# Separate gather table for the first graph, with later zero fill and weight loads at start-up

A Trainium2 kernel in raw Bass, reviewed for correctness before it was run.

## The reference

~~~python
import numpy as np
import jax
import jax.numpy as jnp
def _softmax(x, axis=-1):
    return jax.nn.softmax(x, axis=axis)
def _gelu(x):
    return jax.nn.gelu(x, approximate=True)
def _silu(x):
    return jax.nn.silu(x)
def _sigmoid(x):
    return jax.nn.sigmoid(x)
def _layernorm(x, axis=-1, eps=1e-5):
    m = jnp.mean(x, axis=axis, keepdims=True)
    v = jnp.var(x, axis=axis, keepdims=True)
    return (x - m) / jnp.sqrt(v + eps)
def _scatter_add(tgt, idx, src, axis=0):
    return tgt.at[idx].add(src)
def _segment_sum(src, seg, n):
    return jax.ops.segment_sum(src, seg, n)
kernel_name = 'mk_adj_preln_d2_adj_256_de66d6'
def setup_inputs(seed: int = 0):
    np.random.seed(seed)
    _w = jnp.asarray
    def _rec_inputs():
        import jax
        import jax.numpy as jnp
        _gk = jax.random.key(seed)
        x = -0.0005146 + 1 * jax.random.normal(jax.random.fold_in(_gk, 1), (8, 2048, 256), jnp.float32)
        _w = (1.0 + jnp.arange(2048, dtype=jnp.float32)) ** -0.5
        _w = _w / _w.mean()
        _pij = jnp.clip(0.015625 * _w[:, None] * _w[None, :], 0.0, 1.0)
        _a = jax.random.uniform(jax.random.fold_in(_gk, 2), (8, 2048, 2048)) < _pij
        adj = _a.astype(jnp.int32)
        return x, adj
    x, adj = _rec_inputs()
    def _L0_gnn_setup():
        import jax, jax.numpy as jnp
        import numpy as np
        B, N, C, OUT, S = (4, 2048, 256, 256, 25)
        DENSITY = 0.008
        key = jax.random.key(seed)
        kA, kX, kW = jax.random.split(key, 3)
        A = jax.random.bernoulli(kA, DENSITY, (B, N, N)).astype(jnp.int32)
        X = jax.random.normal(kX, (B, N, C), dtype=jnp.float32)
        W = jax.random.normal(kW, (2 * C, OUT), dtype=jnp.float32) * np.float32(1.0 / np.sqrt(2 * C))
        b = jnp.zeros((OUT,), dtype=jnp.float32)
        return {'A': A, 'X': X, 'W': W, 'b': b}
    _L0_gnn_all = _L0_gnn_setup()
    _L0_gnn_in = {k: v for k, v in _L0_gnn_all.items() if k in ('W', 'b', )}
    del _L0_gnn_all
    def _L1_gnn_setup():
        import jax, jax.numpy as jnp
        import numpy as np
        NEG_BIG = -9000000000000000.0
        ALPHA = 0.2
        key = jax.random.key(seed)
        k1, k2, k3, k4 = jax.random.split(key, 4)
        B, N, Fin, Fout = (8, 2048, 256, 256)
        h = jax.random.normal(k1, (B, N, Fin), dtype=jnp.float32)
        adj = jax.random.randint(k2, (B, N, N), 0, 2, dtype=jnp.int32)
        limW = 1.414 * np.sqrt(6.0 / (Fin + Fout))
        W = jax.random.uniform(k3, (Fin, Fout), jnp.float32, -limW, limW)
        lima = 1.414 * np.sqrt(6.0 / (2 * Fout + 1))
        a = jax.random.uniform(k4, (2 * Fout, 1), jnp.float32, -lima, lima)
        return {'h': h, 'adj': adj, 'W': W, 'a': a}
    _L1_gnn_all = _L1_gnn_setup()
    _L1_gnn_in = {k: v for k, v in _L1_gnn_all.items() if k in ('W', 'a', )}
    del _L1_gnn_all
    return {
        "x": x,
        "adj": adj,
        "L0_gnn_W": _L0_gnn_in["W"],
        "L0_gnn_b": _L0_gnn_in["b"],
        "L1_gnn_W": _L1_gnn_in["W"],
        "L1_gnn_a": _L1_gnn_in["a"],
    }
def reference(x, adj, L0_gnn_W, L0_gnn_b, L1_gnn_W, L1_gnn_a):
    import jax
    import jax.numpy as jnp
    def _L0_gnn_ref(A, X, W, b):
        import jax, jax.numpy as jnp
        import numpy as np
        B, N, C, OUT, S = (4, 2048, 256, 256, 25)
        DENSITY = 0.008
        mask = A != 0
        neg_inf = jnp.float32(-jnp.inf)
        pri = -jnp.arange(N, dtype=jnp.float32)
        scores = jnp.where(mask, pri, neg_inf)
        vals, idx = jax.lax.top_k(scores, S)
        valid = vals > neg_inf
        feats = jax.vmap(lambda x, i: x[i])(X, idx)
        feats = jnp.where(valid[..., None], feats, neg_inf)
        agg = feats.max(axis=2)
        degree = mask.sum(axis=-1)
        agg = jnp.where((degree <= S)[..., None], jnp.maximum(agg, 0.0), agg)
        h = jnp.concatenate([X, agg], axis=-1)
        out = jax.nn.relu(jnp.einsum('bnf,fo->bno', h, W) + b)
        return out
    def _L1_gnn_ref(h, adj, W, a):
        import jax, jax.numpy as jnp
        import numpy as np
        NEG_BIG = -9000000000000000.0
        ALPHA = 0.2
        Fout = W.shape[1]
        wh = jnp.einsum('bni,io->bno', h, W)
        a1 = a[:Fout, 0]
        a2 = a[Fout:, 0]
        s1 = wh @ a1
        s2 = wh @ a2
        e = jax.nn.leaky_relu(s1[:, :, None] + s2[:, None, :], negative_slope=ALPHA)
        e = jnp.where(adj > 0, e, NEG_BIG)
        attention = jax.nn.softmax(e, axis=2)
        h_prime = jnp.einsum('bmn,bno->bmo', attention, wh)
        return h_prime
    h = jnp.maximum(_layernorm(x, axis=-1), 0.0)
    x = x + _L0_gnn_ref(adj, h, L0_gnn_W, L0_gnn_b)
    h = jnp.maximum(_layernorm(x, axis=-1), 0.0)
    x = x + _L1_gnn_ref(h, adj, L1_gnn_W, L1_gnn_a)
    return x
_drawn_inputs = setup_inputs
def setup_inputs(seed=0):
    import zlib
    import numpy as np
    out = dict(_drawn_inputs(seed))
    spreads = {'L0_gnn_b': (0.0, 0.1)}
    factors = {}
    for name, (base, spread) in spreads.items():
        noise = np.random.default_rng([zlib.crc32(name.encode()), seed]).standard_normal(out[name].shape)
        drawn = base * np.exp(spread * noise) if base else spread * noise
        out[name] = jnp.asarray(drawn.astype(out[name].dtype))
    for name, factor in factors.items():
        out[name] = (out[name] * factor).astype(out[name].dtype)
    return out
~~~

## The kernel before

This version passed the check below.

~~~python
from contextlib import ExitStack
import concourse.bass as bass
from concourse import mybir
P = 128
GRAPHS, NODES, CH = 8, 2048, 256
PICKS = 25
TILES_PER_GRAPH = NODES // P
TILES = GRAPHS * TILES_PER_GRAPH
TABLE_ROWS = NODES + 1
TABLE_GRAPHS = 3
ZERO_RUN = (TABLE_GRAPHS - 1) * TABLE_ROWS * CH // P
ROUNDS = (PICKS + 7) // 8
GROUP = 8
GROUPS = NODES // GROUP
TOP = 8 * ROUNDS
NORM_LEAD, UPDATE_LAG, MASK_LAG, ATTEND_LAG, MULTIPLY_LAG, RESULT_LAG = 18, 2, 17, 18, 19, 20
LN_EPS = 1e-5
NEWTON_STEPS = 3
ROOT_PARTS = 2 + 3 * NEWTON_STEPS
NORM_PARTS = ROOT_PARTS + 3
KEY_PARTS = 5 + 2 * ROUNDS
ROOT_GUESS = 0x5F3759DF
LEAKY_SLOPE = 0.2
NEG_BIG = -9e15
CHUNKS = NODES // 512
PHASES = [
    (0, 2, "np", "np"),
    (2, 4, "npu", "npu"),
    (4, 16, "npu", "npu"),
    (16, 18, "npu", "npuo"),
    (18, 20, "npuoca", "npuocam"),
    (20, 22, "npuocamr", "npuocamr"),
    (22, 110, "npuocamr", "npuocamr"),
    (110, 128, "puocamr", "puocamr"),
    (128, 130, "uocamr", "uocamr"),
    (130, 132, "ocamr", "oamr"),
    (132, 144, "oamr", "oamr"),
    (144, 146, "oamr", "amr"),
    (146, 148, "mr", "r"),
]
def run_steps(eng, body):
    for first, end, even, odd in PHASES:
        if end - first == 2:
            body(first, 0, even)
            body(first + 1, 1, odd)
            continue
        with eng.Fori(0, (end - first) // 2) as pair:
            body(pair * 2 + first, 0, even)
            body(pair * 2 + (first + 1), 1, odd)
def wait(eng, sem, count):
    if not isinstance(count, int) or count > 0:
        eng.wait_ge(sem, count)
def hold(eng, sem, count):
    eng.wait_ge(sem, count)
    eng.nop(nofuse=True)
def in_slot(tile, slot):
    return (tile - slot) // 2 + 1
def graph_layers(nc, x, adj, w0, b0, w1, a1, out):
    fp32, bf16 = mybir.dt.float32, mybir.dt.bfloat16
    i32, u32 = mybir.dt.int32, mybir.dt.uint32
    ALU = mybir.AluOpType
    ACT = mybir.ActivationFunctionType
    AX = mybir.AxisListType
    x_rows = x.rearrange("g n c -> (g n) c")
    adj_rows = adj.rearrange("g n m -> (g n) m")
    out_rows = out.rearrange("g n c -> (g n) c")
    table = nc.dram_tensor("table", [TABLE_GRAPHS * TABLE_ROWS, CH], fp32, kind="Internal").ap()
    x1_rows = nc.dram_tensor("x1_rows", [GRAPHS * NODES, CH], fp32, kind="Internal").ap()
    def tile_rows(rows, tile):
        return rows[bass.ds(tile * P, P), :]
    def table_tile(tile):
        graph_slot = tile // TILES_PER_GRAPH % TABLE_GRAPHS
        return table[bass.ds(graph_slot * TABLE_ROWS + tile % TILES_PER_GRAPH * P, P), :]
    with ExitStack() as ctx:
        def sb(name, shape, dt=fp32):
            return ctx.enter_context(nc.sbuf_tensor(name, shape, dt))
        def ps(name, shape, dt=fp32):
            return ctx.enter_context(nc.psum_tensor(name, shape, dt))
        def sem(name):
            return ctx.enter_context(nc.semaphore(name))
        def sem2(name):
            return [sem(f"{name}{i}") for i in range(2)]
        ident = sb("ident", [P, P])
        ident_b = sb("ident_b", [P, P], bf16)
        ones = sb("ones", [P, P])
        byte_w = sb("byte_w", [P, P // GROUP], bf16)
        group_base = sb("group_base", [P, GROUPS])
        group_bits = sb("group_bits", [P, TOP, GROUP], i32)
        group_off = sb("group_off", [P, TOP, GROUP], i32)
        table_base = sb("table_base", [P, 9])
        w0_sb = sb("w0_sb", [P, 4, CH])
        b0_sb = sb("b0_sb", [1, CH])
        w1s = sb("w1s", [P, 2, CH + 1])
        wa = sb("wa", [P, 4])
        w2_bc = sb("w2_bc", [P, 2, P])
        ln_stats = sb("ln_stats", [P, NORM_LEAD, 6])
        ln_mv = sb("ln_mv", [P, NORM_LEAD, 2])
        ln_var = sb("ln_var", [P, NORM_LEAD])
        ln_root = sb("ln_root", [P, NORM_LEAD])
        ln_err = sb("ln_err", [P, NORM_LEAD])
        ln_scale = sb("ln_scale", [P, 2, 2])
        ln_shift = sb("ln_shift", [P, 2, 2])
        first_scale = sb("first_scale", [P, NORM_LEAD])
        first_shift = sb("first_shift", [P, NORM_LEAD])
        x_norm = sb("x_norm", [P, 2, CH])
        h_out = sb("h_out", [P, 2, CH])
        adj_pick = sb("adj_pick", [P, NODES], i32)
        is_nbr = sb("is_nbr", [P, NODES], bf16)
        is_nbr_t = sb("is_nbr_t", [P, TILES_PER_GRAPH, P], bf16)
        group_val = sb("group_val", [P, 2, GROUPS])
        top_val = sb("top_val", [P, TOP])
        top_int = sb("top_int", [P, TOP], i32)
        top_col = sb("top_col", [P, TOP], i32)
        nbr_bits = sb("nbr_bits", [P, TOP, GROUP], i32)
        col_keys = sb("col_keys", [P, TOP, GROUP])
        keys = sb("keys", [P, 2, TOP * GROUP])
        top_keys = sb("top_keys", [P, TOP])
        picks = sb("picks", [P, 2, PICKS], u32)
        rows = sb("rows", [P, 2, PICKS * CH])
        x_upd = sb("x_upd", [P, 2, CH])
        h_upd = sb("h_upd", [P, 2, CH])
        agg = sb("agg", [P, CH])
        ha_t = sb("ha_t", [P, 4, P])
        x1 = sb("x1", [P, 2, CH])
        h2 = sb("h2", [P, CH])
        h2_t = sb("h2_t", [P, 2, P])
        wh = sb("wh", [P, 2 * TILES_PER_GRAPH, CH + 1])
        s1 = sb("s1", [P, 2 * TILES_PER_GRAPH])
        s2 = sb("s2", [P, 2 * NODES])
        adj_att = sb("adj_att", [P, NODES], i32)
        off_mask = sb("off_mask", [P, NODES], bf16)
        s2_cur = sb("s2_cur", [P, NODES])
        row_max = sb("row_max", [P, 1])
        e = sb("e", [P, 2, NODES])
        neg_pre = sb("neg_pre", [P, 1])
        neg_max = sb("neg_max", [P, 2])
        prob_t = sb("prob_t", [P, CHUNKS, 4, P])
        inv_sum = sb("inv_sum", [P, 1])
        x1_att = sb("x1_att", [P, 2, CH])
        result = sb("result", [P, 2, CH])
        zeros = wh[:].rearrange("p t c -> p (t c)")[:, 0:ZERO_RUN]
        first_x = rows[:, 0, 0:NORM_LEAD * CH].rearrange("p (t c) -> p t c", c=CH)
        first_h = rows[:, 1, 0:NORM_LEAD * CH].rearrange("p (t c) -> p t c", c=CH)
        a_bc, a_prod = e[:, 0, 0:2 * CH], e[:, 0, 2 * CH:3 * CH]
        ident_zero = e[:, 1, 0:P]
        group_base_i = adj_att[:, 0:GROUPS]
        table_base_i = adj_att[:, GROUPS:GROUPS + 9]
        update_ps = ps("update_ps", [P, 512])
        y_ps, wh_ps, s2_ps = update_ps[:, 0:CH], update_ps[:, 0:CH + 1], update_ps[:, CH + 128:CH + 256]
        nbr_ps = [ps(f"nbr_ps{i}", [P, 8, P], bf16) for i in range(2)]
        byte_ps = ps("byte_ps", [P, 512])
        pt_ps = [ps(f"pt_ps{i}", [P, 4, P]) for i in range(2)]
        att_ps = ps("att_ps", [P, 512])
        weights_loaded, x_first_loaded = sem("weights_loaded"), [sem(f"x_first_loaded{i}") for i in range(3)]
        pool_made, dve_consts_made, wa_made = sem("pool_made"), sem("dve_consts_made"), sem("wa_made")
        ident_made, first_shift_made = sem("ident_made"), sem("first_shift_made")
        zeros_made, zero_stored = sem("zeros_made"), sem("zero_stored")
        x_norm_loaded, adj_pick_loaded, x_upd_loaded = sem2("x_norm_loaded"), sem("adj_pick_loaded"), sem2("x_upd_loaded")
        h_upd_loaded, adj_att_loaded, x1_att_loaded = sem2("h_upd_loaded"), sem("adj_att_loaded"), sem2("x1_att_loaded")
        rows_loaded = sem2("rows_loaded")
        h_stored, x1_stored, result_stored = sem2("h_stored"), sem2("x1_stored"), sem2("result_stored")
        dve_done = sem("dve_done")
        ln_shift_made, h_made = sem("ln_shift_made"), sem("h_made")
        nbr_made, nbr_ps_made, nbr_t_made, byte_made = sem("nbr_made"), sem("nbr_ps_made"), sem("nbr_t_made"), sem("byte_made")
        vals_made, picks_made = sem("vals_made"), sem("picks_made")
        agg_made, ha_ps_made, ha_t_made, y_made = sem("agg_made"), sem("ha_ps_made"), sem("ha_t_made"), sem("y_made")
        x1_made, h2_made, h2_ps_made, h2_t_made = sem("x1_made"), sem("h2_made"), sem("h2_ps_made"), sem("h2_t_made")
        wh_ps_made, s2_made = sem("wh_ps_made"), sem("s2_made")
        s2_cur_made, mask_made, masked_made = sem("s2_cur_made"), sem("mask_made"), sem("masked_made")
        pre_made, neg_max_made, prob_made = sem("pre_made"), sem("neg_max_made"), sem("prob_made")
        pt_ps_made, pt_made, att_made = sem("pt_ps_made"), sem("pt_made"), sem("att_made")
        result_made = sem("result_made")
        block = ctx.enter_context(nc.Block())
        @block.sync
        def _(sp):
            third = NORM_LEAD // 3
            for i, loaded in enumerate(x_first_loaded):
                sp.dma_start(first_x[:, i * third:(i + 1) * third, :],
                             x_rows[i * third * P:(i + 1) * third * P, :].rearrange("(t p) c -> p t c", p=P)
                             ).then_inc(loaded, 16)
            sp.dma_start(adj_pick[:], tile_rows(adj_rows, 0)).then_inc(adj_pick_loaded, 16)
            sp.dma_start(w1s[:, :, 0:CH], w1.rearrange("(k p) o -> p k o", p=P)).then_inc(weights_loaded, 16)
            sp.dma_start(a_bc, a1.rearrange("n a -> a n").broadcast_to([P, 2 * CH])).then_inc(weights_loaded, 16)
            sp.dma_start(w0_sb[:], w0.rearrange("(k p) o -> p k o", p=P)).then_inc(weights_loaded, 16)
            sp.dma_start(b0_sb[:], b0.rearrange("(a n) -> a n", a=1)).then_inc(weights_loaded, 16)
            def store_first():
                sp.wait_ge(zeros_made, 1)
                sp.dma_start(table[NODES:TABLE_ROWS, :], zeros[0:1, 0:CH]).then_inc(zero_stored, 16)
                others = table[TABLE_ROWS:TABLE_GRAPHS * TABLE_ROWS, :].rearrange("r c -> (r c)")
                sp.dma_start(others.rearrange("(p f) -> p f", p=P), zeros).then_inc(zero_stored, 16)
                for tile in range(NORM_LEAD):
                    if tile == TILES_PER_GRAPH:
                        sp.wait_ge(zero_stored, 32)
                        for stored in h_stored:
                            sp.wait_ge(stored, TILES_PER_GRAPH // 2 * 16)
                    sp.wait_ge(h_made, tile + 1)
                    sp.dma_start(table_tile(tile), first_h[:, tile, :]).then_inc(h_stored[tile % 2], 16)
            def step(k, slot, stages):
                nrm, upd, mask, mul = k + NORM_LEAD, k - UPDATE_LAG, k - MASK_LAG, k - MULTIPLY_LAG
                if "p" in stages and not (isinstance(k, int) and k == 0):
                    sp.wait_ge(nbr_made, k)
                    sp.dma_start(adj_pick[:], tile_rows(adj_rows, k)).then_inc(adj_pick_loaded, 16)
                if "o" in stages:
                    wait(sp, mask_made, mask)
                    sp.dma_start(adj_att[:], tile_rows(adj_rows, mask)).then_inc(adj_att_loaded, 16)
                if "u" in stages:
                    wait(sp, x1_made, upd - 1)
                    sp.dma_start(x_upd[:, slot, :], tile_rows(x_rows, upd)).then_inc(x_upd_loaded[slot], 16)
                    wait(sp, ha_ps_made, upd - 1)
                    wait(sp, h_stored[slot], in_slot(upd, slot) * 16)
                    sp.dma_start(h_upd[:, slot, :], table_tile(upd)).then_inc(h_upd_loaded[slot], 16)
                if "n" in stages:
                    wait(sp, h_made, nrm - 1)
                    sp.dma_start(x_norm[:, slot, :], tile_rows(x_rows, nrm)).then_inc(x_norm_loaded[slot], 16)
                if "m" in stages:
                    wait(sp, result_made, mul - 1)
                    wait(sp, x1_stored[1 - slot], in_slot(mul, 1 - slot) * 16)
                    sp.dma_start(x1_att[:, 1 - slot, :], tile_rows(x1_rows, mul)).then_inc(x1_att_loaded[1 - slot], 16)
                if isinstance(k, int) and k == 0:
                    store_first()
            run_steps(sp, step)
            for stored in (*h_stored, *x1_stored, *result_stored):
                sp.wait_ge(stored, TILES // 2 * 16)
            sp.wait_ge(zero_stored, 32)
        @block.gpsimd
        def _(pool):
            pool.memset(ident_zero, 0.0).then_inc(pool_made, 1)
            pool.memset(ones[:], 1.0).then_inc(pool_made, 1)
            pool.memset(byte_w[:], 0.0).then_inc(pool_made, 1)
            pool.iota(group_base_i, [[-GROUPS, GROUPS]], base=GROUPS * GROUPS, channel_multiplier=0).then_inc(pool_made, 1)
            pool.iota(table_base_i, [[0, 3], [TABLE_ROWS, TABLE_GRAPHS]], base=NODES,
                      channel_multiplier=0).then_inc(pool_made, 1)
            pool.iota(group_off[:], [[0, TOP], [1, GROUP]], base=0, channel_multiplier=0).then_inc(pool_made, 1)
            for o in range(GROUP):
                pool.memset(group_bits[:, :, o:o + 1], 1 << (GROUP - 1 - o)).then_inc(pool_made, 1)
            pool.wait_ge(pool_made, 14)
            pool.affine_select(out=ident[:], in_=ident_zero, compare_op=ALU.not_equal, fill=1.0, base=0,
                               pattern=[[-1, P]], channel_multiplier=1).then_inc(pool_made, 1)
            for o in range(GROUP):
                pool.affine_select(out=byte_w[:], in_=byte_w[:], compare_op=ALU.not_equal,
                                   fill=float(1 << (GROUP - 1 - o)), base=-o,
                                   pattern=[[-GROUP, P // GROUP]], channel_multiplier=1).then_inc(pool_made, 1)
                pool.wait_ge(pool_made, 16 + o)
            pool.memset(zeros, 0.0).then_inc(zeros_made, 1)
            pool.wait_ge(zero_stored, 32)
            def step(k, slot, stages):
                if "p" in stages:
                    graph = k // TILES_PER_GRAPH
                    for stored in h_stored:
                        pool.wait_ge(stored, (graph + 1) * (TILES_PER_GRAPH // 2 * 16))
                    if isinstance(k, int) and k == 0:
                        pool.wait_ge(h_made, NORM_LEAD)
                    if isinstance(k, int) and k == 1:
                        for stored in h_stored:
                            pool.wait_ge(stored, NORM_LEAD // 2 * 16)
                    wait(pool, agg_made, k - 1)
                    hold(pool, picks_made, k + 1)
                    for i in range(PICKS):
                        pool.indirect_dma_start(
                            out=rows[:, slot, i * CH:(i + 1) * CH], out_offset=None, in_=table,
                            in_offset=bass.IndirectOffsetOnAxis(ap=picks[:, slot, i:i + 1], axis=0),
                        ).then_inc(rows_loaded[slot], 16)
            run_steps(pool, step)
        @block.vector
        def _(dve):
            dones = [0]
            def done(instruction):
                instruction.then_inc(dve_done, 1)
                dones[0] += 1
                return dones[0]
            def after(count):
                dve.wait_ge(dve_done, count)
            def restart():
                after(dones[0])
                dve.sem_clear(dve_done)
                dones[0] = 0
            def norm_root(part, scale, columns):
                var, root, err = ln_var[:, columns], ln_root[:, columns], ln_err[:, columns]
                if part == 0:
                    return dve.tensor_scalar(var, ln_mv[:, columns, 1], LN_EPS, None, ALU.add)
                if part == 1:
                    return dve.tensor_scalar(root.bitcast(i32), var.bitcast(i32), -0.5, float(ROOT_GUESS),
                                             ALU.mult, ALU.add)
                if part % 3 == 2:
                    return dve.tensor_tensor(err, root, root, ALU.mult)
                if part % 3 == 0:
                    return dve.scalar_tensor_tensor(err, err, -0.5, var, ALU.mult, ALU.mult)
                return dve.scalar_tensor_tensor(scale if part == ROOT_PARTS - 1 else root, err, 1.5, root,
                                                ALU.add, ALU.mult)
            for tile in range(NORM_LEAD):
                if tile % (NORM_LEAD // 3) == 0:
                    dve.wait_ge(x_first_loaded[tile // (NORM_LEAD // 3)], 16)
                last = dve.bn_stats(ln_stats[:, tile, :], first_x[:, tile, :])
            done(last)
            dve.wait_ge(pool_made, 23)
            dve.tensor_copy(group_base[:], group_base_i).then_inc(dve_consts_made, 1)
            dve.tensor_copy(table_base[:], table_base_i).then_inc(dve_consts_made, 1)
            dve.tensor_copy(ident_b[:], ident[:]).then_inc(dve_consts_made, 1)
            dve.wait_ge(dve_consts_made, 3)
            restart()
            def first_norm():
                for tile in range(NORM_LEAD):
                    last = dve.bn_aggr(ln_mv[:, tile, :], ln_stats[:, tile, :])
                after(done(last))
                for part in range(ROOT_PARTS):
                    after(done(norm_root(part, first_scale[:], slice(0, NORM_LEAD))))
                dve.scalar_tensor_tensor(first_shift[:], ln_mv[:, :, 0], -1.0, first_scale[:], ALU.mult,
                                         ALU.mult).then_inc(first_shift_made, 1)
            def weight_constants():
                dve.wait_ge(weights_loaded, 64)
                for half in range(2):
                    for k in range(2):
                        n = 2 * half + k
                        after(done(dve.tensor_tensor(a_prod, w1s[:, k, 0:CH], a_bc[:, half * CH:(half + 1) * CH], ALU.mult)))
                        after(done(dve.tensor_reduce(out=wa[:, n:n + 1], in_=a_prod, axis=AX.X, op=ALU.add)))
                for k in range(2):
                    dve.tensor_copy(w1s[:, k, CH:CH + 1], wa[:, k:k + 1]).then_inc(dve_consts_made, 1)
                    dve.tensor_scalar(w2_bc[:, k, :], ones[:], wa[:, 2 + k:3 + k], None,
                                      ALU.mult).then_inc(dve_consts_made, 1)
                dve.wait_ge(zero_stored, 32)
                dve.memset(wh[:, :, CH:CH + 1], 1.0).then_inc(dve_consts_made, 1)
                dve.wait_ge(dve_consts_made, 8)
            def step(k, slot, stages):
                nrm, upd, mask = k + NORM_LEAD, k - UPDATE_LAG, k - MASK_LAG
                att, res = k - ATTEND_LAG, k - RESULT_LAG
                if "p" in stages:
                    wait(dve, nbr_ps_made, k * 2)
                    dve.wait_ge(adj_pick_loaded, (k + 1) * 16)
                    dve.tensor_scalar(is_nbr[:], adj_pick[:], 0, None, ALU.not_equal).then_inc(nbr_made, 1)
                if isinstance(k, int) and k == 0:
                    first_norm()
                def maximum(part):
                    quarter = slice(part * CH // 4, (part + 1) * CH // 4)
                    return dve.tensor_reduce(
                        out=agg[:, quarter], in_=rows[:, slot, :].rearrange("p (k c) -> p c k", c=CH)[:, quarter, :],
                        axis=AX.X, op=ALU.max)
                def group_round(part):
                    n = part // 2
                    eight, now, then = top_val[:, 8 * n:8 * n + 8], group_val[:, n % 2, :], group_val[:, 1 - n % 2, :]
                    if part % 2 == 0:
                        return done(dve.max(eight, now))
                    return done(dve.match_replace(then, eight, now, 0.0))
                def make_mask():
                    dve.wait_ge(adj_att_loaded, (mask + 1) * 16)
                    wait(dve, masked_made, mask)
                    dve.tensor_scalar(off_mask[:], adj_att[:], 0, NEG_BIG, ALU.is_le,
                                      ALU.mult).then_inc(mask_made, 1)
                if "u" in stages:
                    dve.wait_ge(rows_loaded[slot], in_slot(upd, slot) * (PICKS * 16))
                    wait(dve, ha_ps_made, upd)
                    for part in range(3):
                        maximum(part)
                    maximum(3).then_inc(agg_made, 1)
                if "p" in stages:
                    dve.wait_ge(byte_made, k + 1)
                    based = done(dve.scalar_tensor_tensor(group_val[:, 1, :], byte_ps[:, 0:GROUPS], 0.0, group_base[:],
                                                          ALU.is_gt, ALU.mult))
                if "p" in stages:
                    after(based)
                    dve.tensor_tensor(group_val[:, 0, :], group_val[:, 1, :], byte_ps[:, 0:GROUPS],
                                      ALU.add).then_inc(vals_made, 1)
                if "a" in stages:
                    dve.wait_ge(mask_made, att + 1)
                    wait(dve, pt_ps_made, (att - 1) * CHUNKS)
                    if "c" in stages:
                        dve.wait_ge(s2_cur_made, att + 1)
                    dve.nop(nofuse=True)
                    dve.tensor_tensor_reduce(out=e[:, slot, :], in0=s2_cur[:], in1=off_mask[:], scale=1.0,
                                             scalar=-3.0e38, op0=ALU.add, op1=ALU.max,
                                             accum_out=row_max[:]).then_inc(masked_made, 1)
                if "p" in stages:
                    hold(dve, vals_made, k + 1)
                    grouped = group_round(0)
                if "o" in stages:
                    make_mask()
                if "p" in stages:
                    after(grouped)
                    grouped = group_round(1)
                if "a" in stages:
                    dve.wait_ge(masked_made, att + 1)
                    pre = done(dve.tensor_scalar(neg_pre[:], row_max[:], s1[:, bass.ds(att % (2 * TILES_PER_GRAPH), 1)],
                                                 -1.0, ALU.add, ALU.mult))
                if "r" in stages:
                    dve.wait_ge(att_made, res + 1)
                    inv = done(dve.reciprocal(inv_sum[:], att_ps[:, CH:CH + 1]))
                if "p" in stages:
                    after(grouped)
                    grouped = group_round(2)
                if "n" in stages:
                    dve.wait_ge(x_norm_loaded[slot], in_slot(nrm - NORM_LEAD, slot) * 16)
                    wait(dve, h_made, nrm - 1)
                    stats = done(dve.bn_stats(ln_stats[:, 0, :], x_norm[:, slot, :]))
                if "p" in stages:
                    after(grouped)
                    grouped = group_round(3)
                if "r" in stages:
                    dve.wait_ge(x1_att_loaded[slot], in_slot(res, slot) * 16)
                    wait(dve, result_stored[slot], (in_slot(res, slot) - 1) * 16)
                    after(inv)
                    dve.scalar_tensor_tensor(result[:, slot, :], att_ps[:, 0:CH], inv_sum[:], x1_att[:, slot, :],
                                             ALU.mult, ALU.add).then_inc(result_made, 1)
                if "p" in stages:
                    for part in range(4, 2 * ROUNDS - 1):
                        after(grouped)
                        grouped = group_round(part)
                if "u" in stages:
                    dve.wait_ge(y_made, upd + 1)
                    dve.wait_ge(x_upd_loaded[slot], in_slot(upd, slot) * 16)
                    wait(dve, x1_stored[slot], (in_slot(upd, slot) - 1) * 16)
                    dve.scalar_tensor_tensor(x1[:, slot, :], y_ps, 0.0, x_upd[:, slot, :], ALU.max,
                                             ALU.add).then_inc(x1_made, 1)
                    wait(dve, h2_made, upd - 1)
                def leaky():
                    dve.wait_ge(pre_made, att + 1)
                    dve.scalar_tensor_tensor(e[:, slot, :], e[:, slot, :], LEAKY_SLOPE, e[:, slot, :], ALU.mult, ALU.max)
                    wait(dve, prob_made, att - 1)
                    after(pre)
                    dve.scalar_tensor_tensor(neg_max[:, slot:slot + 1], neg_pre[:], LEAKY_SLOPE, neg_pre[:], ALU.mult,
                                             ALU.min).then_inc(neg_max_made, 1)
                c = slice(0 if "n" in stages else 1, 2 if "u" in stages else 1)
                last_norm = last_key = 0
                def norm_part(part):
                    if part == 0:
                        if "u" not in stages:
                            return stats
                        dve.wait_ge(x1_made, upd + 1)
                        return done(dve.bn_stats(ln_stats[:, 1, :], x1[:, slot, :]))
                    after(last_norm)
                    if part == 1:
                        if "n" in stages:
                            last = dve.bn_aggr(ln_mv[:, 0, :], ln_stats[:, 0, :])
                        if "u" in stages:
                            last = dve.bn_aggr(ln_mv[:, 1, :], ln_stats[:, 1, :])
                        return done(last)
                    if part < NORM_PARTS - 1:
                        return done(norm_root(part - 2, ln_scale[:, slot, c], c))
                    dve.scalar_tensor_tensor(ln_shift[:, slot, c], ln_mv[:, c, 0], -1.0, ln_scale[:, slot, c],
                                             ALU.mult, ALU.mult).then_inc(ln_shift_made, 1)
                def key_part(part):
                    wide = [P, TOP, GROUP]
                    after(last_key)
                    if part == 0:
                        return done(dve.tensor_copy(top_int[:], top_val[:]))
                    if part == 1:
                        return done(dve.tensor_scalar(top_col[:], top_int[:], 8, 3, ALU.logical_shift_right,
                                                      ALU.logical_shift_left))
                    if part == 2:
                        return done(dve.tensor_tensor(nbr_bits[:], top_int[:].unsqueeze(2).broadcast_to(wide),
                                                      group_bits[:], ALU.bitwise_and))
                    if part == 3:
                        return done(dve.tensor_tensor(col_keys[:], top_col[:].unsqueeze(2).broadcast_to(wide),
                                                      group_off[:], ALU.subtract))
                    if part == 4:
                        return done(dve.scalar_tensor_tensor(
                            keys[:, 0, :], nbr_bits[:].rearrange("p t o -> p (t o)"), 0,
                            col_keys[:].rearrange("p t o -> p (t o)"), ALU.not_equal, ALU.mult))
                    if part < KEY_PARTS - 1:
                        n = (part - 5) // 2
                        eight, now, then = top_keys[:, 8 * n:8 * n + 8], keys[:, n % 2, :], keys[:, 1 - n % 2, :]
                        if part % 2 == 1:
                            return done(dve.max(eight, now))
                        return done(dve.match_replace(then, eight, now, 0.0))
                    dve.tensor_scalar(picks[:, slot, :], top_keys[:, 0:PICKS], -1.0,
                                      table_base[:, bass.ds(k // TILES_PER_GRAPH, 1)], ALU.mult,
                                      ALU.add).then_inc(picks_made, 1)
                if "p" in stages:
                    last_key = grouped
                for part in range(max(NORM_PARTS, KEY_PARTS)):
                    if part < KEY_PARTS and "p" in stages:
                        last_key = key_part(part)
                    if part < NORM_PARTS and ("n" in stages or "u" in stages):
                        last_norm = norm_part(part)
                    if part == 0 and "a" in stages:
                        leaky()
                if isinstance(k, int) and k == 0:
                    weight_constants()
                restart()
            run_steps(dve, step)
        @block.scalar
        def _(act):
            def first_tiles():
                act.wait_ge(first_shift_made, 1)
                for tile in range(NORM_LEAD):
                    act.activation(first_h[:, tile, :], first_x[:, tile, :], ACT.Relu,
                                   bias=first_shift[:, tile:tile + 1],
                                   scale=first_scale[:, tile:tile + 1]).then_inc(h_made, 1)
            def step(k, slot, stages):
                nrm, upd, att = k + NORM_LEAD, k - UPDATE_LAG, k - ATTEND_LAG
                mul, res = k - MULTIPLY_LAG, k - RESULT_LAG
                if "p" in stages:
                    for half in range(2):
                        act.wait_ge(nbr_ps_made, k * 2 + half + 1)
                        if half == 0:
                            wait(act, byte_made, k)
                        act.activation(is_nbr_t[:, 8 * half:8 * half + 8, :], nbr_ps[half][:],
                                       ACT.Copy).then_inc(nbr_t_made, 1)
                if isinstance(k, int) and k == 0:
                    first_tiles()
                if "c" in stages:
                    graph = att // TILES_PER_GRAPH
                    act.wait_ge(s2_made, (graph + 1) * TILES_PER_GRAPH)
                    wait(act, masked_made, att)
                    act.activation(s2_cur[:], s2[:, bass.ds(graph % 2 * NODES, NODES)],
                                   ACT.Copy).then_inc(s2_cur_made, 1)
                def copy_chunk(q):
                    act.wait_ge(pt_ps_made, mul * CHUNKS + q + 1)
                    if q == 0:
                        wait(act, att_made, mul)
                    act.activation(prob_t[:, q, :, :], pt_ps[q % 2][:], ACT.Copy).then_inc(pt_made, 1)
                def add_s1():
                    act.wait_ge(masked_made, att + 1)
                    act.activation(e[:, slot, :], e[:, slot, :], ACT.Identity,
                                   bias=s1[:, bass.ds(att % (2 * TILES_PER_GRAPH), 1)]).then_inc(pre_made, 1)
                if "u" in stages:
                    act.wait_ge(ha_ps_made, upd + 1)
                    wait(act, y_made, upd)
                    act.activation(ha_t[:].rearrange("p j n -> p (j n)"), update_ps[:], ACT.Copy).then_inc(ha_t_made, 1)
                if "u" not in stages and "a" in stages:
                    add_s1()
                if "m" in stages:
                    copy_chunk(0)
                    copy_chunk(1)
                if "u" in stages and "a" in stages:
                    add_s1()
                if "m" in stages:
                    copy_chunk(2)
                    copy_chunk(3)
                if "a" in stages:
                    act.wait_ge(neg_max_made, att + 1)
                    act.activation(e[:, slot, :], e[:, slot, :], ACT.Exp,
                                   bias=neg_max[:, slot:slot + 1]).then_inc(prob_made, 1)
                if "r" in stages:
                    act.wait_ge(result_made, res + 1)
                    act.dma_start(tile_rows(out_rows, res), result[:, slot, :]).then_inc(result_stored[slot], 16)
                if "u" in stages:
                    act.wait_ge(ln_shift_made, k + 1)
                    wait(act, h2_ps_made, upd)
                    act.activation(h2[:], x1[:, slot, :], ACT.Relu, bias=ln_shift[:, slot, 1:2],
                                   scale=ln_scale[:, slot, 1:2]).then_inc(h2_made, 1)
                    act.dma_start(tile_rows(x1_rows, upd), x1[:, slot, :]).then_inc(x1_stored[slot], 16)
                    act.wait_ge(h2_ps_made, upd + 1)
                    wait(act, wh_ps_made, upd)
                    act.activation(h2_t[:].rearrange("p j n -> p (j n)"), update_ps[:, 0:2 * P],
                                   ACT.Copy).then_inc(h2_t_made, 1)
                if "n" in stages:
                    act.wait_ge(ln_shift_made, k + 1)
                    wait(act, h_stored[slot], (in_slot(nrm, slot) - 1) * 16)
                    act.activation(h_out[:, slot, :], x_norm[:, slot, :], ACT.Relu, bias=ln_shift[:, slot, 0:1],
                                   scale=ln_scale[:, slot, 0:1]).then_inc(h_made, 1)
                    act.wait_ge(h_made, nrm + 1)
                    act.dma_start(table_tile(nrm), h_out[:, slot, :]).then_inc(h_stored[slot], 16)
                if "u" in stages:
                    place = upd % (2 * TILES_PER_GRAPH)
                    act.wait_ge(wh_ps_made, upd + 1)
                    act.activation(wh[:, bass.ds(place, 1), 0:CH], wh_ps[:, 0:CH], ACT.Copy)
                    act.activation(s1[:, bass.ds(place, 1)], wh_ps[:, CH:CH + 1], ACT.Copy)
                    act.activation(s2[:, bass.ds(place * P, P)], s2_ps, ACT.Copy).then_inc(s2_made, 1)
            run_steps(act, step)
        @block.tensor
        def _(pe):
            pe.wait_ge(pool_made, 23)
            pe.wait_ge(dve_consts_made, 3)
            def step(k, slot, stages):
                upd, mul = k - UPDATE_LAG, k - MULTIPLY_LAG
                if isinstance(k, int) and k == UPDATE_LAG:
                    pe.wait_ge(weights_loaded, 64)
                    pe.wait_ge(dve_consts_made, 8)
                if "p" in stages:
                    pe.wait_ge(nbr_made, k + 1)
                    for half in range(2):
                        wait(pe, nbr_t_made, (k - 1) * 2 + half + 1)
                        for j in range(8):
                            col = (8 * half + j) * P
                            last = pe.transpose(nbr_ps[half][:, j, :], is_nbr[:, col:col + P], ident_b[:])
                        last.then_inc(nbr_ps_made, 1)
                    wait(pe, vals_made, k)
                    pe.wait_ge(nbr_t_made, k * 2 + 2)
                    width = P // GROUP
                    for j in range(TILES_PER_GRAPH):
                        last = pe.matmul(byte_ps[:, j * width:(j + 1) * width], is_nbr_t[:, j, :], byte_w[:],
                                         start=True, stop=True)
                    last.then_inc(byte_made, 1)
                def transpose_chunk(q):
                    wait(pe, pt_made, mul * CHUNKS + q - 1)
                    for j in range(4):
                        col = (4 * q + j) * P
                        last = pe.transpose(pt_ps[q % 2][:, j, :], e[:, 1 - slot, col:col + P], ident[:])
                    last.then_inc(pt_ps_made, 1)
                def multiply_chunk(q):
                    pe.wait_ge(pt_made, mul * CHUNKS + q + 1)
                    for j in range(4):
                        node_tile = 4 * q + j
                        place = mul // TILES_PER_GRAPH % 2 * TILES_PER_GRAPH + node_tile
                        last = pe.matmul(att_ps[:, 0:CH + 1], prob_t[:, q, j, :], wh[:, bass.ds(place, 1), :],
                                         start=node_tile == 0, stop=node_tile == TILES_PER_GRAPH - 1)
                    if q == CHUNKS - 1:
                        last.then_inc(att_made, 1)
                if "m" in stages:
                    pe.wait_ge(prob_made, mul + 1)
                    transpose_chunk(0)
                    transpose_chunk(1)
                if "u" in stages:
                    wait(pe, s2_made, upd)
                    pe.wait_ge(h_upd_loaded[slot], in_slot(upd, slot) * 16)
                    pe.wait_ge(agg_made, upd + 1)
                    for j in range(4):
                        half = (h_upd[:, slot, :] if j < 2 else agg[:])[:, j % 2 * P:(j % 2 + 1) * P]
                        last = pe.transpose(update_ps[:, j * P:(j + 1) * P], half, ident[:])
                    last.then_inc(ha_ps_made, 1)
                    pe.wait_ge(ha_t_made, upd + 1)
                    for j in range(4):
                        pe.matmul(y_ps, ha_t[:, j, :], w0_sb[:, j, :], start=j == 0, stop=False)
                    pe.matmul(y_ps, ones[0:1, :], b0_sb[:], start=False, stop=True).then_inc(y_made, 1)
                if "m" in stages:
                    transpose_chunk(2)
                    wait(pe, result_made, mul)
                    multiply_chunk(0)
                    transpose_chunk(3)
                    multiply_chunk(1)
                    multiply_chunk(2)
                    multiply_chunk(3)
                if "u" in stages:
                    pe.wait_ge(h2_made, upd + 1)
                    for j in range(2):
                        last = pe.transpose(update_ps[:, j * P:(j + 1) * P], h2[:, j * P:(j + 1) * P], ident[:])
                    last.then_inc(h2_ps_made, 1)
                    pe.wait_ge(h2_t_made, upd + 1)
                    for j in range(2):
                        pe.matmul(wh_ps, h2_t[:, j, :], w1s[:, j, :], start=j == 0, stop=j == 1)
                    for j in range(2):
                        last = pe.matmul(s2_ps, w2_bc[:, j, :], h2_t[:, j, :], start=j == 0, stop=j == 1)
                    last.then_inc(wh_ps_made, 1)
            run_steps(pe, step)
_INS = ["x", "adj", "L0_gnn_W", "L0_gnn_b", "L1_gnn_W", "L1_gnn_a"]
def kernel(**inputs):
    import numpy as np
    import concourse.bacc as bacc
    from concourse.bass_utils import run_bass_kernel_spmd
    nc = bacc.Bacc("TRN2", target_bir_lowering=False, num_devices=1)
    arrays, args = {}, []
    for name in _INS:
        array = np.ascontiguousarray(inputs[name])
        arrays[name] = array
        args.append(nc.dram_tensor(name, array.shape, mybir.dt.from_np(array.dtype), kind="ExternalInput").ap())
    out = nc.dram_tensor("out", (GRAPHS, NODES, CH), mybir.dt.float32, kind="ExternalOutput").ap()
    graph_layers(nc, *args, out)
    ran = run_bass_kernel_spmd(nc, [arrays], core_ids=[0])
    return ran.results[0]["out"]
~~~

## The change

The change shortens the start of the kernel. Graph 0 gets its own DRAM table, `first_table`, so its gathers need only two small zero rows and its own sixteen tiles, and no longer wait for two whole table slots to be cleared. The bulk clears of slots 0 and 2 and the weight loads move behind the first stores. The waits on `zero_stored` move to Pool at step 16, VectorE at step 1 and ScalarE at step 2.

~~~diff
--- before.py
+++ after.py
@@ -7,9 +7,9 @@
 TILES_PER_GRAPH = NODES // P
 TILES = GRAPHS * TILES_PER_GRAPH
 TABLE_ROWS = NODES + 1
 TABLE_GRAPHS = 3
-ZERO_RUN = (TABLE_GRAPHS - 1) * TABLE_ROWS * CH // P
+ZERO_RUN = TABLE_ROWS * CH // P
 ROUNDS = (PICKS + 7) // 8
 GROUP = 8
 GROUPS = NODES // GROUP
 TOP = 8 * ROUNDS
@@ -23,12 +23,12 @@
 LEAKY_SLOPE = 0.2
 NEG_BIG = -9e15
 CHUNKS = NODES // 512
 PHASES = [
-    (0, 2, "np", "np"),
-    (2, 4, "npu", "npu"),
-    (4, 16, "npu", "npu"),
-    (16, 18, "npu", "npuo"),
+    (0, 2, "npf", "npf"),
+    (2, 4, "npfuh", "npfuh"),
+    (4, 16, "npfuh", "npfuh"),
+    (16, 18, "npuh", "npuho"),
     (18, 20, "npuoca", "npuocam"),
     (20, 22, "npuocamr", "npuocamr"),
     (22, 110, "npuocamr", "npuocamr"),
     (110, 128, "puocamr", "puocamr"),
@@ -64,8 +64,9 @@
     x_rows = x.rearrange("g n c -> (g n) c")
     adj_rows = adj.rearrange("g n m -> (g n) m")
     out_rows = out.rearrange("g n c -> (g n) c")
     table = nc.dram_tensor("table", [TABLE_GRAPHS * TABLE_ROWS, CH], fp32, kind="Internal").ap()
+    first_table = nc.dram_tensor("first_table", [TABLE_ROWS, CH], fp32, kind="Internal").ap()
     x1_rows = nc.dram_tensor("x1_rows", [GRAPHS * NODES, CH], fp32, kind="Internal").ap()
     def tile_rows(rows, tile):
         return rows[bass.ds(tile * P, P), :]
     def table_tile(tile):
@@ -153,9 +154,9 @@
         att_ps = ps("att_ps", [P, 512])
         weights_loaded, x_first_loaded = sem("weights_loaded"), [sem(f"x_first_loaded{i}") for i in range(3)]
         pool_made, dve_consts_made, wa_made = sem("pool_made"), sem("dve_consts_made"), sem("wa_made")
         ident_made, first_shift_made = sem("ident_made"), sem("first_shift_made")
-        zeros_made, zero_stored = sem("zeros_made"), sem("zero_stored")
+        zeros_made, zero_row_stored, zero_stored = sem("zeros_made"), sem("zero_row_stored"), sem("zero_stored")
         x_norm_loaded, adj_pick_loaded, x_upd_loaded = sem2("x_norm_loaded"), sem("adj_pick_loaded"), sem2("x_upd_loaded")
         h_upd_loaded, adj_att_loaded, x1_att_loaded = sem2("h_upd_loaded"), sem("adj_att_loaded"), sem2("x1_att_loaded")
         rows_loaded = sem2("rows_loaded")
         h_stored, x1_stored, result_stored = sem2("h_stored"), sem2("x1_stored"), sem2("result_stored")
@@ -178,24 +179,27 @@
                 sp.dma_start(first_x[:, i * third:(i + 1) * third, :],
                              x_rows[i * third * P:(i + 1) * third * P, :].rearrange("(t p) c -> p t c", p=P)
                              ).then_inc(loaded, 16)
             sp.dma_start(adj_pick[:], tile_rows(adj_rows, 0)).then_inc(adj_pick_loaded, 16)
-            sp.dma_start(w1s[:, :, 0:CH], w1.rearrange("(k p) o -> p k o", p=P)).then_inc(weights_loaded, 16)
-            sp.dma_start(a_bc, a1.rearrange("n a -> a n").broadcast_to([P, 2 * CH])).then_inc(weights_loaded, 16)
-            sp.dma_start(w0_sb[:], w0.rearrange("(k p) o -> p k o", p=P)).then_inc(weights_loaded, 16)
-            sp.dma_start(b0_sb[:], b0.rearrange("(a n) -> a n", a=1)).then_inc(weights_loaded, 16)
-            def store_first():
+            def first_transfers():
                 sp.wait_ge(zeros_made, 1)
-                sp.dma_start(table[NODES:TABLE_ROWS, :], zeros[0:1, 0:CH]).then_inc(zero_stored, 16)
-                others = table[TABLE_ROWS:TABLE_GRAPHS * TABLE_ROWS, :].rearrange("r c -> (r c)")
-                sp.dma_start(others.rearrange("(p f) -> p f", p=P), zeros).then_inc(zero_stored, 16)
-                for tile in range(NORM_LEAD):
-                    if tile == TILES_PER_GRAPH:
-                        sp.wait_ge(zero_stored, 32)
-                        for stored in h_stored:
-                            sp.wait_ge(stored, TILES_PER_GRAPH // 2 * 16)
+                for tables_row in (first_table[NODES:TABLE_ROWS, :], table[2 * TABLE_ROWS - 1:2 * TABLE_ROWS, :]):
+                    sp.dma_start(tables_row, zeros[0:1, 0:CH]).then_inc(zero_row_stored, 16)
+                for tile in range(TILES_PER_GRAPH):
+                    sp.wait_ge(h_made, tile + 1)
+                    sp.dma_start(tile_rows(first_table, tile), first_h[:, tile, :]).then_inc(h_stored[tile % 2], 16)
+                sp.dma_start(w1s[:, :, 0:CH], w1.rearrange("(k p) o -> p k o", p=P)).then_inc(weights_loaded, 16)
+                sp.dma_start(a_bc, a1.rearrange("n a -> a n").broadcast_to([P, 2 * CH])).then_inc(weights_loaded, 16)
+                sp.dma_start(w0_sb[:], w0.rearrange("(k p) o -> p k o", p=P)).then_inc(weights_loaded, 16)
+                sp.dma_start(b0_sb[:], b0.rearrange("(a n) -> a n", a=1)).then_inc(weights_loaded, 16)
+                for stored in h_stored:
+                    sp.wait_ge(stored, TILES_PER_GRAPH // 2 * 16)
+                for tile in range(TILES_PER_GRAPH, NORM_LEAD):
                     sp.wait_ge(h_made, tile + 1)
                     sp.dma_start(table_tile(tile), first_h[:, tile, :]).then_inc(h_stored[tile % 2], 16)
+                for graph in (0, 2):
+                    slot_rows = table[graph * TABLE_ROWS:(graph + 1) * TABLE_ROWS, :].rearrange("r c -> (r c)")
+                    sp.dma_start(slot_rows.rearrange("(p f) -> p f", p=P), zeros).then_inc(zero_stored, 16)
             def step(k, slot, stages):
                 nrm, upd, mask, mul = k + NORM_LEAD, k - UPDATE_LAG, k - MASK_LAG, k - MULTIPLY_LAG
                 if "p" in stages and not (isinstance(k, int) and k == 0):
                     sp.wait_ge(nbr_made, k)
@@ -207,18 +211,19 @@
                     wait(sp, x1_made, upd - 1)
                     sp.dma_start(x_upd[:, slot, :], tile_rows(x_rows, upd)).then_inc(x_upd_loaded[slot], 16)
                     wait(sp, ha_ps_made, upd - 1)
                     wait(sp, h_stored[slot], in_slot(upd, slot) * 16)
-                    sp.dma_start(h_upd[:, slot, :], table_tile(upd)).then_inc(h_upd_loaded[slot], 16)
+                    h_rows = tile_rows(first_table, upd) if "h" in stages else table_tile(upd)
+                    sp.dma_start(h_upd[:, slot, :], h_rows).then_inc(h_upd_loaded[slot], 16)
                 if "n" in stages:
                     wait(sp, h_made, nrm - 1)
                     sp.dma_start(x_norm[:, slot, :], tile_rows(x_rows, nrm)).then_inc(x_norm_loaded[slot], 16)
                 if "m" in stages:
                     wait(sp, result_made, mul - 1)
                     wait(sp, x1_stored[1 - slot], in_slot(mul, 1 - slot) * 16)
                     sp.dma_start(x1_att[:, 1 - slot, :], tile_rows(x1_rows, mul)).then_inc(x1_att_loaded[1 - slot], 16)
                 if isinstance(k, int) and k == 0:
-                    store_first()
+                    first_transfers()
             run_steps(sp, step)
             for stored in (*h_stored, *x1_stored, *result_stored):
                 sp.wait_ge(stored, TILES // 2 * 16)
             sp.wait_ge(zero_stored, 32)
@@ -241,24 +246,27 @@
                                    fill=float(1 << (GROUP - 1 - o)), base=-o,
                                    pattern=[[-GROUP, P // GROUP]], channel_multiplier=1).then_inc(pool_made, 1)
                 pool.wait_ge(pool_made, 16 + o)
             pool.memset(zeros, 0.0).then_inc(zeros_made, 1)
-            pool.wait_ge(zero_stored, 32)
             def step(k, slot, stages):
                 if "p" in stages:
                     graph = k // TILES_PER_GRAPH
                     for stored in h_stored:
                         pool.wait_ge(stored, (graph + 1) * (TILES_PER_GRAPH // 2 * 16))
                     if isinstance(k, int) and k == 0:
+                        pool.wait_ge(zero_row_stored, 32)
                         pool.wait_ge(h_made, NORM_LEAD)
+                    if isinstance(k, int) and k == TILES_PER_GRAPH:
+                        pool.wait_ge(zero_stored, 32)
                     if isinstance(k, int) and k == 1:
                         for stored in h_stored:
                             pool.wait_ge(stored, NORM_LEAD // 2 * 16)
                     wait(pool, agg_made, k - 1)
                     hold(pool, picks_made, k + 1)
                     for i in range(PICKS):
                         pool.indirect_dma_start(
-                            out=rows[:, slot, i * CH:(i + 1) * CH], out_offset=None, in_=table,
+                            out=rows[:, slot, i * CH:(i + 1) * CH], out_offset=None,
+                            in_=first_table if "f" in stages else table,
                             in_offset=bass.IndirectOffsetOnAxis(ap=picks[:, slot, i:i + 1], axis=0),
                         ).then_inc(rows_loaded[slot], 16)
             run_steps(pool, step)
         @block.vector
@@ -316,11 +324,9 @@
                 for k in range(2):
                     dve.tensor_copy(w1s[:, k, CH:CH + 1], wa[:, k:k + 1]).then_inc(dve_consts_made, 1)
                     dve.tensor_scalar(w2_bc[:, k, :], ones[:], wa[:, 2 + k:3 + k], None,
                                       ALU.mult).then_inc(dve_consts_made, 1)
-                dve.wait_ge(zero_stored, 32)
-                dve.memset(wh[:, :, CH:CH + 1], 1.0).then_inc(dve_consts_made, 1)
-                dve.wait_ge(dve_consts_made, 8)
+                dve.wait_ge(dve_consts_made, 7)
             def step(k, slot, stages):
                 nrm, upd, mask = k + NORM_LEAD, k - UPDATE_LAG, k - MASK_LAG
                 att, res = k - ATTEND_LAG, k - RESULT_LAG
                 if "p" in stages:
@@ -473,8 +479,11 @@
                     if part == 0 and "a" in stages:
                         leaky()
                 if isinstance(k, int) and k == 0:
                     weight_constants()
+                if isinstance(k, int) and k == 1:
+                    dve.wait_ge(zero_stored, 32)
+                    dve.memset(wh[:, :, CH:CH + 1], 1.0).then_inc(dve_consts_made, 1)
                 restart()
             run_steps(dve, step)
         @block.scalar
         def _(act):
@@ -486,8 +495,10 @@
                                    scale=first_scale[:, tile:tile + 1]).then_inc(h_made, 1)
             def step(k, slot, stages):
                 nrm, upd, att = k + NORM_LEAD, k - UPDATE_LAG, k - ATTEND_LAG
                 mul, res = k - MULTIPLY_LAG, k - RESULT_LAG
+                if isinstance(k, int) and k == UPDATE_LAG:
+                    act.wait_ge(zero_stored, 32)
                 if "p" in stages:
                     for half in range(2):
                         act.wait_ge(nbr_ps_made, k * 2 + half + 1)
                         if half == 0:
~~~

## The check

The check is the build for the chip, then a run in the instruction-level simulator with its race detector on. The run must end, and the outputs must be finite and agree with the reference within bounds. The ways it can end:

A. it passes
B. a data race: two accesses to the same memory (SBUF, PSUM or DRAM) that nothing orders, a PSUM bank conflict among them
C. a semaphore race: a wait that different increments can meet, or an increment or clear that is not ordered with a wait and can change what the wait sees
D. deadlock or hang: instructions wait on each other for ever, whether the build finds the cycle, the simulator stops, or the run times out
E. NaN or inf turns up in an output or on the way
F. wrong values: finite, but they differ from the reference by more than the check allows
G. a read of memory that was never written or still holds another tile's data, or an access out of bounds
H. the build refuses the kernel: no space, an operand or instruction that the hardware rules do not allow, or a check of the builder such as low-precision accumulation
I. the chip stops the program with an error

## The review, before the run

**Table contents, highest risk.** Graph 0 uses base `NODES`, so its picks lie in 0..2048. These index `first_table`, which has 2049 rows.
- Rows 0..2047 come from tiles 0..15. Row 2048 comes from the zero-row store.
- Pool at k=0 waits `h_stored` ≥128 on both semaphores and `pool.wait_ge(zero_row_stored, 32)`, so every row is written and ordered.
- From k=16 gathers read `table`. Slots 0 and 2 are filled whole, slot 1 by tiles 16..31, and its zero row is `2 * TABLE_ROWS - 1` = 4097 = 2049+2048.
- Pool at k=16 waits `zero_stored` 32 and `h_stored` 256, so the whole table is initialised by then.

**Stage letters.**
- "f" covers k=0..15.
- "h" covers k=2..17, which is upd=0..15, exactly the tiles in `first_table`. Step 18 has upd=16 and returns to `table_tile`.
- The integer tests k==1, 2 and 16 fall in two-step phases, where k is a Python int, so the waits are emitted.

**Bulk clear against later stores.** ScalarE first stores into slot 2 at tile 32 (k=14) and into slot 0 at tile 48 (k=30). It waits `zero_stored` at k=2. Tiles 16..19 go to slot 1, which the bulk clear does not touch. Tile 31 ends at row 4096, one short of the separate zero row.

**`zeros` aliasing `wh`, the place that deserves the least trust.** `ZERO_RUN` is 2049·256/128 = 4098, inside 32·257 = 8224.
- The two bulk reads are ordered before the ones-column memset by VectorE's wait on `zero_stored`, and before ScalarE's `wh` write by its own wait.
- The zero-row DMAs read `wh[0, 0, 0:256]`, and ScalarE never waits on `zero_row_stored`.
- The edge exists through other engines. Pool waits `zero_row_stored` before the k=0 gathers, VectorE waits `rows_loaded` at k=2, PE waits `agg_made`, and ScalarE waits `ha_ps_made` before it writes `wh`.
- VectorE's memset touches column 256, the first element past that read, so the two do not overlap.
- Without its own wait, the memset is ordered before ScalarE's `wh` writes by PE's `dve_consts_made` 8 at k=2, followed by `wh_ps_made`.

**Semaphore counts.**
- `dve_consts_made`: 3 + 4 = 7 is the new VectorE wait. The memset makes 8, which PE awaits.
- `zero_row_stored`: 2·16 = 32. `zero_stored`: 2·16 = 32. `weights_loaded`: 4·16 = 64.
- `h_stored`: 8 stores each reach 128, and SP still waits for that before tiles 16 and 17. No later increment can therefore meet the 128 waits. ScalarE waits 144 before tile 18, so Pool's 144 at k=1 is exact too.

**Deadlock.** In step 0 SP needs `zeros_made` and `h_made`.
- `h_made` needs `first_norm`, which VectorE runs before `weight_constants`, so the delayed weight loads close no cycle.
- The zero stores follow `h_made` 18 and SP's own store completions. Nothing they need depends on VectorE finishing step 1 or ScalarE entering step 2.

**Buffers reused.**
- `rows` slot 0 (`first_x`) is guarded by `h_made` 18.
- `rows` slot 1 (`first_h`) is guarded by `h_stored` 144 on both semaphores. Those stores still increment the same semaphores although their destination changed.
- The `a_bc` load into `e[:, 0]` now lands later, but attention first uses `e` at k=18. `ident_zero` lies in slot 1.

**Gather against concurrent stores.** ScalarE storing to other slots during a gather is the same pattern as in the passing version. No new overlapping rows appear, and slot 0 has one reader graph fewer.

**Shapes and numerics.** 2049·256 divides by 128. The row copies are [1,256] to [1,256]. Matmuls, PSUM banks and arithmetic are untouched.

Chances: A 92%, B 3%, C 1%, D 1%, E 0.5%, F 1%, G 1%, H 0.4%, I 0.1%.
Forecast: A.

## The result

The version passed the check.

## An earlier try

An earlier version of this change failed with a semaphore race:

~~~text
SemaphoreRace: Pool (I-769) waits for semaphore $124 h_stored0 >= 128, which can be met by SP (I-62) (incremented it to 16), SP (I-66) (incremented it to 32), SP (I-70) (incremented it to 48), SP (I-74) (incremented it to 64), SP (I-78) (incremented it to 80), SP (I-82) (incremented it to 96), SP (I-86) (incremented it to 112), SP (I-90) (incremented it to 128) and also by SP (I-66) (incremented it to 32), SP (I-70) (incremented it to 48), SP (I-74) (incremented it to 64), SP (I-78) (incremented it to 80), SP (I-82) (incremented it to 96), SP (I-86) (incremented it to 112), SP (I-90) (incremented it to 128), SP (I-94) (incremented it to 144): on hardware the wait may pass after either.
~~~

From that version to this one:

~~~diff
--- before.py
+++ after.py
@@ -184,14 +184,18 @@
                 sp.wait_ge(zeros_made, 1)
                 for tables_row in (first_table[NODES:TABLE_ROWS, :], table[2 * TABLE_ROWS - 1:2 * TABLE_ROWS, :]):
                     sp.dma_start(tables_row, zeros[0:1, 0:CH]).then_inc(zero_row_stored, 16)
-                for tile in range(NORM_LEAD):
+                for tile in range(TILES_PER_GRAPH):
                     sp.wait_ge(h_made, tile + 1)
-                    rows_to = tile_rows(first_table, tile) if tile < TILES_PER_GRAPH else table_tile(tile)
-                    sp.dma_start(rows_to, first_h[:, tile, :]).then_inc(h_stored[tile % 2], 16)
+                    sp.dma_start(tile_rows(first_table, tile), first_h[:, tile, :]).then_inc(h_stored[tile % 2], 16)
                 sp.dma_start(w1s[:, :, 0:CH], w1.rearrange("(k p) o -> p k o", p=P)).then_inc(weights_loaded, 16)
                 sp.dma_start(a_bc, a1.rearrange("n a -> a n").broadcast_to([P, 2 * CH])).then_inc(weights_loaded, 16)
                 sp.dma_start(w0_sb[:], w0.rearrange("(k p) o -> p k o", p=P)).then_inc(weights_loaded, 16)
                 sp.dma_start(b0_sb[:], b0.rearrange("(a n) -> a n", a=1)).then_inc(weights_loaded, 16)
+                for stored in h_stored:
+                    sp.wait_ge(stored, TILES_PER_GRAPH // 2 * 16)
+                for tile in range(TILES_PER_GRAPH, NORM_LEAD):
+                    sp.wait_ge(h_made, tile + 1)
+                    sp.dma_start(table_tile(tile), first_h[:, tile, :]).then_inc(h_stored[tile % 2], 16)
                 for graph in (0, 2):
                     slot_rows = table[graph * TABLE_ROWS:(graph + 1) * TABLE_ROWS, :].rearrange("r c -> (r c)")
                     sp.dma_start(slot_rows.rearrange("(p f) -> p f", p=P), zeros).then_inc(zero_stored, 16)
@@ -321,7 +325,7 @@
                     dve.tensor_copy(w1s[:, k, CH:CH + 1], wa[:, k:k + 1]).then_inc(dve_consts_made, 1)
                     dve.tensor_scalar(w2_bc[:, k, :], ones[:], wa[:, 2 + k:3 + k], None,
                                       ALU.mult).then_inc(dve_consts_made, 1)
-                dve.wait_ge(dve_consts_made, 8)
+                dve.wait_ge(dve_consts_made, 7)
             def step(k, slot, stages):
                 nrm, upd, mask = k + NORM_LEAD, k - UPDATE_LAG, k - MASK_LAG
                 att, res = k - ATTEND_LAG, k - RESULT_LAG
~~~

## Which parts matter

Each of these was run through the same check:

- the change without its part at lines 320 to 490 (from `dve.wait_ge(zero_stored, 32)`) of the kernel before: passed the check

## Why

**The shared count on `h_stored`.** The earlier try decides this place. It stored all eighteen lead tiles in one loop, and the check stopped it: "Pool (I-769) waits for semaphore $124 h_stored0 >= 128".

By `h_stored[tile % 2]`, the first semaphore takes the even tiles 0, 2, ..., 16. That is nine stores of 16, ending at 144. The message lists the same nine, and "SP (I-94) (incremented it to 144)" is the ninth, tile 16.

With nine in flight, 128 can be made without the first store, tile 0. The Trainium skill's "DMA: Bandwidth & Descriptors" gives the same arithmetic: increments of DMAs in flight on one semaphore mix.

This version waits in SP, `sp.wait_ge(stored, TILES_PER_GRAPH // 2 * 16)`, after eight stores on each semaphore and before tiles 16 and 17. So 128 can only mean tiles 0 to 15. ScalarE's tile 18 follows its own wait for (10 - 1)·16 = 144, so Pool's 144 at step 1 is exact too. The kernel before had the SP wait inside `if tile == TILES_PER_GRAPH:`, and the earlier try had lost it.

**The count on `dve_consts_made`.** Three copies and four instructions in `weight_constants` make 7. The memset in step 1 makes 8, which PE awaits at step 2.

The earlier try still had `dve.wait_ge(dve_consts_made, 8)` at the end of `weight_constants`. The diff between the tries does not touch the memset, so it already stood in step 1, later on the same engine. In code order the wait comes first and its eighth increment after it, so VectorE would have waited on itself. This is by count. The printed error is the semaphore race, and the wait for 8 alone was not run.

**`zeros` inside `wh`.** The bulk clears read elements 0 to 4097 of `wh` per partition, including ones-columns. VectorE waits `dve.wait_ge(zero_stored, 32)` before the memset. The memset then feeds PE's wait for 8, PE's products feed `wh_ps_made`, and ScalarE writes `wh` after that.

The run without the part at lines 320 to 490 passed. There the memset and its wait stay in step 0, and ScalarE's new `act.wait_ge(zero_stored, 32)` is absent. So ScalarE's wait is not needed in that form, and the chain above also exists in the full version.

**The zero rows.** They have their own semaphore, 2·16 = 32, awaited by Pool before the first gather. ScalarE's `wh` writes follow through `rows_loaded`, `agg_made` and `ha_ps_made`. Sharing `zero_stored` would have put four DMAs on one count, so a wait for 32 could have been met by others; not run.

**Which table.** "f" covers steps 0 to 15 and "h" steps 2 to 17 (updates 0 to 15), both exactly graph 0. Slots 0 and 2 are cleared whole. Slot 1 is filled by tiles 16 to 31, with row 4097 as its zero row. An "f" at step 16 would send graph 1's indices, from 2049 up, past `first_table`'s 2049 rows; not run.

**Not settled.** No run removes the new Pool wait at step 16, or ScalarE's wait alone from the full version. By the code, Pool's step 16 already waits on `agg_made` 15, which VectorE reaches after its step-1 wait. Whether the start is faster is not shown.

## On a chip

A pass in the simulator does not show that start-up became shorter; no timing is printed. The ordering should carry over so far as it rests on full semaphore counts, which the Trainium skill's "DMA: Bandwidth & Descriptors" gives as the only proof that data has landed; no chip run is shown.

## The review in hindsight

The forecast was right. The deciding step was the count on `h_stored`: "8 stores each reach 128, and SP still waits for that before tiles 16 and 17. No later increment can therefore meet the 128 waits." The earlier try failed at exactly that place once the SP wait was missing. The count of 7 and 8 on `dve_consts_made` was the second good step, since the earlier try had the wrong number there.

One attribution was right but named only one of two orderings. For the bulk clears the review ordered ScalarE's `wh` write "by its own wait". The run with the VectorE and ScalarE parts left out passed without that wait. The chain through `dve_consts_made` 8 and `wh_ps_made`, which the review used only for the memset, already orders those writes. The place it trusted least, `zeros` inside `wh`, held; the place where the earlier try broke was the `h_stored` count.

## What to carry to other kernels

When a start-up loop of DMAs is rewritten, look for waits inside the old loop that kept later increments of a shared semaphore from meeting an earlier threshold. Count how many increments can be in flight when each wait is reached: here nine stores of 16 in flight against a wait for 128 were a race, while eight make exactly 128. When an incrementing instruction moves to a later step, recount every wait on that semaphore, above all a wait on the same engine that now comes before it.
